# A change to a kernel

A Trainium2 kernel in raw Bass. Each change is traced through the code before it is run; then its result is given, and at the end why.

## The inputs

From the reference program:

~~~python
kernel_name = 'mk_recurrent_d2_jaxref_r8_0a98ec'
~~~

The reference program's inputs, by name, type and shape:

~~~text
L0_attn_x: float32 [4, 512, 256]
L0_attn_wq: float32 [256, 2048]
L0_attn_wk: float32 [256, 512]
L0_attn_wv: float32 [256, 64]
L0_attn_wo: float32 [256, 256]
L0_ffn_w_gate_up: float32 [2048, 256]
L0_ffn_w_proj: float32 [256, 1024]
L1_attn_Wq: float32 [256, 256]
L1_attn_bq: float32 [256]
L1_attn_Wk: float32 [256, 256]
L1_attn_bk: float32 [256]
L1_attn_Wv: float32 [256, 256]
L1_attn_bv: float32 [256]
L1_attn_Wo: float32 [256, 256]
L1_attn_bo: float32 [256]
L1_ffn_W0: float32 [1024, 256]
L1_ffn_bias0: float32 [1024]
L1_ffn_W1: float32 [256, 1024]
L1_ffn_bias1: float32 [256]
~~~

## The kernel

This version passes the check below. Parts that the changes do not touch are left out, as marked.

~~~python
import numpy as np
import concourse.bass as bass
from concourse import mybir
from contextlib import ExitStack
F32 = mybir.dt.float32
F32R = mybir.dt.float32r
BF16 = mybir.dt.bfloat16
F16 = mybir.dt.float16
ALU = mybir.AluOpType
ACT = mybir.ActivationFunctionType
AX = mybir.AxisListType
P = 128
B, SEQ, DIM = 4, 512, 256
TT = SEQ // P
DC = DIM // P
EPS = 1e-5
NH, NKV, DQK, DV = 16, 4, 128, 16
REP = NH // NKV
WIN, FRONT = 64, 32
SCALE0 = 1.0 / float(np.sqrt(np.float32(DQK)))
WKEYS = WIN + P
UNIT_W = WKEYS + FRONT
MASKED = -1e30
SLOT = 32
DVE1 = DV + 1
HID = 1024
HC = HID // P
GS = 64
EPS_RMS = float(np.finfo(np.float32).eps)
HD = 16
GH = 4
# ... lines 32 to 34 left out
MROW = DATA_ROWS
RSQRT = 13
# ... lines 37 to 39 left out
        self.sem, self.per = sem, per
    def at(self, b, count):
        return b * self.per + count
# ... lines 43 to 64 left out
def build(nc, A, out):
    ctx = ExitStack()
    with ctx:
        def sb(name, shape, dt=F32):
            return ctx.enter_context(nc.sbuf_tensor(name, shape, dt))
        def sem(name):
# ... lines 71 to 88 stand in the diff
        bo_bc = sb("bo_bc", [P, DIM])
        b1_bc = sb("b1_bc", [P, DIM])
# ... lines 91 to 95 left out
        identb = sb("identb", [P, P], BF16)
# ... lines 97 to 112 stand in the diff
        rden = sb("rden", [P, S16])
        Qr = sb("Qr", [P, 2, GH, SEQ], F32R)
        Kr = sb("Kr", [P, 2, GH, SEQ], F32R)
        mx1 = sb("mx1", [P, 2, 4 * GH])
        nm1 = sb("nm1", [P, 2, 4 * GH])
# ... lines 118 to 124 stand in the diff
        region = sb("region", [P, REGION])
        def cut(at, *dims):
            n = int(np.prod(dims))
            names = "abcd"[:len(dims)]
            v = region[:, at:at + n]
            if len(dims) == 1:
                return v
            return v.rearrange(f"p ({' '.join(names)}) -> p {' '.join(names)}",
                               **{c: d for c, d in zip(names, dims)})
# ... lines 134 to 136 left out
        Sm = cut(SM_AT, 2, REP, UNIT_W)
        PT = cut(PT_AT, 2, 2, SEQ)
# ... lines 139 to 161 stand in the diff
        jobs = misc_jobs()
        at = {name: n for n, name in enumerate(jobs)}
# ... lines 164 to 166 left out
        L0T = NKV * (2 * TT - 1)
# ... lines 168 to 174 stand in the diff
        m_loaded = [sig(f"m_loaded{k}", 2 * 32) for k in range(2)]
# ... lines 176 to 188 stand in the diff
        swap_done = sig("swap_done", 2 * 5 * NKV)
        sin_done = sig("sin_done", 5 * NKV)
        rope_done = sig("rope_done", 5 * NKV)
# ... lines 192 to 206 left out
        g_ready = sig("g_ready", 2 * TT)
# ... lines 208 to 218 stand in the diff
        mrlo_ready = sig("mrlo_ready", NG)
        p1_ready = sig("p1_ready", 4 * NH)
# ... lines 221 to 237 stand in the diff
                "up": lambda: [(h_ready, n + 1)],
# ... lines 239 to 247 left out
        def misc(name):
            return m_bank[at[name] % 3]
        def misc_take(pe, b, name):
            n = at[name] - 3
            for signal, count in released(jobs[n]):
                if n >= 0:
                    pe.wait_ge(signal.sem, signal.at(b, count))
                elif b > 0:
                    pe.wait_ge(signal.sem, signal.at(b - 1, count))
        def misc_done(ins, name):
            ins.then_inc(misc_full.sem, 1)
        def misc_wait(eng, b, name):
            eng.wait_ge(misc_full.sem, misc_full.at(b, at[name] + 1))
# ... lines 261 to 282 stand in the diff
                sp.dma_start(scratch[j], stage.bitcast(F32)).then_inc(spilled.sem, 16)
            def deal(b, g):
                sp.wait_ge(spilled.sem, spilled.at(b, 16 * (g // 2 + 1)))
                if g >= 2 or b:
                    sp.wait_ge(o_full.sem, o_full.at(b, NKV + g - 1 if g >= 2 else 0))
# ... lines 288 to 294 left out
            def max_rows(b, g):
                sp.wait_ge(mrhi_ready.sem, mrhi_ready.at(b, g + 1))
                sp.wait_ge(mrlo_ready.sem, mrlo_ready.at(b, g + 1))
                for part in range(2):
                    row = MROW + part
                    sp.dma_start(Qr[row:row + 1, g % 2, :, :].bitcast(F32)
                                 .rearrange("o h (t c) -> o (h t) c", c=P), mr[:, part, :].bitcast(F32)).then_inc(m_loaded[g % 2].sem, 16)
            def store(b, t):
# ... lines 303 to 331 stand in the diff
                spill(b, 1)
# ... lines 333 to 339 left out
            for k in range(2):
                sp.wait_ge(out_stored[k].sem, out_stored[k].at(B // 2, 0))
        @block.gpsimd
        def _(pool):
            def chunks(ap):
                return ap.rearrange("(c p) n -> p c n", p=P)
# ... lines 346 to 353 stand in the diff
                g, i = r // 5, r % 5
                dst = kT[:, g % 2, :] if i == 0 else qT[:, g % 2, i - 1, :]
# ... lines 356 to 359 left out
                pool.wait_ge(cos_done.sem, cos_done.at(b, r + 1))
                nc.gpsimd.tensor_tensor(dst, dst, sw[:, r % 2, :], ALU.add)\
                    .then_inc(rope_done.sem, 1)
            def squares(b, i):
# ... lines 364 to 369 left out
                nc.gpsimd.tensor_tensor(sq[:, 0, :], H[:, i, :], H[:, i, :], ALU.mult)\
                    .then_inc(sq_step.sem, 1)
# ... lines 372 to 377 stand in the diff
                    rotate(b, r)
                for s in range(NKV * TT):
                    for r in rope_at(s):
                        rotate(b, r)
                    if s % 2 == 1:
# ... lines 383 to 389 stand in the diff
                act.dma_start(dst[:, :], A[src]).then_inc(w_loaded, 16)
# ... lines 391 to 416 stand in the diff
                    act.wait_ge(rope_done.sem, rope_done.at(b, max(r - 1, 0)))
                src = misc(("rope", r))
# ... lines 419 to 441 left out
            def high_part(b, j):
# ... lines 443 to 447 left out
                if j % 2 == 0:
                    src = src.rearrange("p (q s) -> p q s", s=S16)
                    dst = dst.rearrange("p (s q) -> p q s", s=S16)
                nc.scalar.activation(dst, src, ACT.Identity, bias=bqk_sb[:, j:j + 1])\
                    .then_inc(hi_ready.sem, 1)
            for b in range(B):
# ... lines 454 to 459 stand in the diff
                for s in range(NKV * TT + 1):
# ... lines 461 to 467 left out
                    if s >= 1:
# ... lines 469 to 475 stand in the diff
                high_part(b, 1)
                for i in range(HC):
                    if i == 4:
# ... lines 479 to 487 stand in the diff
                    nc.scalar.activation(mr[:, 0, :], misc(("mt", g))[0:4 * GH, 0:P], ACT.Copy)\
                        .then_inc(mrhi_ready.sem, 1)
                max_high(0)
                for g in range(NG):
                    for i in range(4 * GH):
                        n = 4 * GH * g + i
                        act.wait_ge(t_full.sem, t_full.at(b, L0T + n + 1))
                        nc.scalar.activation(P1[:, n % 8, :], t_bank[n % 2][:, :], ACT.Exp, scale=SCALE1)\
                            .then_inc(p1_ready.sem, 1)
# ... lines 497 to 525 stand in the diff
                    name = ("xt", layer, c)
                    misc_take(pe, b, name)
                    for t in range(TT):
                        mm = nc.tensor.transpose(misc(name)[:, t * P:(t + 1) * P],
                                                 xn[:, t, c * P:(c + 1) * P], ident[:, :])
                    misc_done(mm, name)
                pe.wait_ge(xnT_ready.sem, xnT_ready.at(b, (layer + 1) * DC))
            def product(b, name, lhs, width=SEQ):
                misc_take(pe, b, name)
                for c in range(DC):
                    mm = nc.tensor.matmul(misc(name)[:, 0:width], lhs(c), xnT[:, c, :],
                                          start=(c == 0), stop=(c == DC - 1))
# ... lines 538 to 548 stand in the diff
                w = NKV * DV
# ... lines 550 to 618 left out
            def token_rows(b, name, lhs, rhs, n, first=None):
                misc_take(pe, b, name)
                if first:
                    first()
                for c in range(n):
                    mm = nc.tensor.matmul(misc(name)[:, 0:DIM], lhs(c), rhs(c),
                                          start=(c == 0), stop=(c == n - 1))
                misc_done(mm, name)
            for b in range(B):
# ... lines 628 to 637 stand in the diff
                rope_job(b, 3)
# ... lines 639 to 655 left out
                pe.wait_ge(h_ready.sem, h_ready.at(b, HC))
                for t in range(TT):
                    rows = slice(t * P, (t + 1) * P)
# ... lines 659 to 661 left out
                pe.wait_ge(ot_ready.sem, ot_ready.at(b, NKV))
# ... lines 663 to 668 stand in the diff
                    product(b, ("qk", j), lambda c: w[:, c, (j // 2) * P:(j // 2 + 1) * P])
                qk_job(0)
                qk_job(1)
                for j in range(2):
                    misc_take(pe, b, ("v1", j))
                    for t in range(2):
                        tok = (2 * j + t) * P
                        for c in range(DC):
                            mm = nc.tensor.matmul(misc(("v1", j))[:, t * DIM:(t + 1) * DIM],
# ... lines 678 to 680 left out
                pe.wait_ge(x16_ready.sem, x16_ready.at(b, DC))
# ... lines 682 to 690 stand in the diff
                qk_job(2)
                qk_job(3)
                def scores1(g, i):
# ... lines 694 to 697 left out
                    else:
                        pe.wait_ge(mx0_done.sem, mx0_done.at(b, NKV * TT * REP))
# ... lines 700 to 735 left out
                for g in range(NG):
                    pe.wait_ge(m_loaded[g % 2].sem, m_loaded[g % 2].at(b, 32 * (g // 2) + 32))
                    LAG, LATE = 3, 4
                    for i in range(4 * GH + LATE):
# ... lines 740 to 746 left out
                        if LAG <= i < 4 * GH + LAG:
# ... lines 748 to 756 stand in the diff
                    token_rows(b, ("wo1", t), lambda c: Y[:, c, rows], lambda c: wo1_sb[:, c, :], 2)
        @block.vector
        def _(dve):
            nc.vector.memset(ones_rows, 1.0).then_inc(const_set, 1)
            nc.vector.memset(ones1[:, :], 1.0).then_inc(const_set, 1)
# ... lines 762 to 796 stand in the diff
                y, ints = rstd[:, :], lambda ap: ap.bitcast(mybir.dt.int32)
# ... lines 798 to 812 left out
            def layernorm(b, layer):
# ... lines 814 to 820 left out
                dve.wait_ge(ln_step.sem, ln_step.at(b, base + TT))
                for t in range(TT):
                    nc.vector.bn_aggr(meanvar[:, t, :], stats[:, t, :]).then_inc(ln_step.sem, 1)
                dve.wait_ge(ln_step.sem, ln_step.at(b, base + 2 * TT))
                rsqrt(meanvar[:, :, 1], 1.0, EPS, ln_step, b, base + 2 * TT)
                if b or layer:
                    dve.wait_ge(xnT_ready.sem, xnT_ready.at(b, layer * DC))
                for t in range(TT):
# ... lines 829 to 834 stand in the diff
                    .rearrange("p (t g d) -> p t g d", g=NKV, d=DV)
                nc.vector.tensor_copy(V0[:, 0:TT, :, 0:DV], src[:, 0:TT]).then_inc(v0_ready.sem, 1)
                m = UNIT_W - P
                nc.vector.tensor_copy(V0[0:m, TT:, :, 0:DV], src[0:m, TT:]).then_inc(v0_ready.sem, 1)
            def times_cos(b, r):
                g, i = r // 5, r % 5
                dst = kT[:, g % 2, :] if i == 0 else qT[:, g % 2, i - 1, :]
                misc_wait(dve, b, ("rope", r))
                nc.vector.tensor_tensor(dst, misc(("rope", r))[:, :], cos_sb[:, :], ALU.mult)\
# ... lines 844 to 868 left out
                nc.vector.tensor_tensor(H[:, i, :], misc(("up", i))[:, :], th[:, i % 2, :], ALU.mult)\
# ... lines 870 to 884 left out
            def outputs1(b, g):
                v = turn_outputs(b, NKV + g)[:, :, 0:HD].rearrange("p (k s) d -> p k s d", k=2)
                dst = Tn[:, :, :, g * 8:(g + 1) * 8].rearrange("p k d s -> p k s d")
                r = rden[:, :].rearrange("p (k s) -> p k s", k=2).unsqueeze(3)\
# ... lines 889 to 894 stand in the diff
            def add_residual(b, t, sg_count, done):
                dve.wait_ge(sg_step.sem, sg_step.at(b, sg_count))
                x = X[:, b % 2, t, :]
                nc.vector.scalar_tensor_tensor(out=x, in0=F[:, t, :], scalar=0.5, in1=x,
# ... lines 899 to 907 stand in the diff
# ... lines 908 to 920 left out
                for t in range(TT):
                    src = misc(("proj", t))
                    misc_wait(dve, b, ("proj", t))
# ... lines 924 to 927 left out
                for t in range(TT):
                    gate_of(b, 0, t, F[:, t, :])
# ... lines 930 to 945 stand in the diff
                    src, hi, lo = misc(("qk", j))[:, :], stage[:, j % 2, 0, :], stage[:, j % 2, 1, :]
                    if j % 2 == 0:
                        src = src.rearrange("p (q s) -> p q s", s=S16)
# ... lines 949 to 955 left out
                for j in range(2):
                    misc_wait(dve, b, ("v1", j))
                    src = misc(("v1", j))[:, :].rearrange("p (t h d) -> p t h d", t=2, d=HD)
                    bias = bv_bc[:, :].rearrange("p (h d) -> p h d", d=HD).unsqueeze(1)\
# ... lines 960 to 970 stand in the diff
                    n = 4 * GH * g + i
# ... lines 972 to 974 left out
                def negate_max(g):
                    dve.wait_ge(mx1_done.sem, mx1_done.at(b, 4 * GH * (g + 1)))
                    nc.vector.tensor_scalar(nm1[:, g % 2, :], mx1[:, g % 2, :], -1.0, None, ALU.mult)\
                        .then_inc(nm1_ready.sem, 1)
                    misc_wait(dve, b, ("mt", g))
                    dve.wait_ge(mrhi_ready.sem, mrhi_ready.at(b, g + 1))
                    nc.vector.tensor_tensor(mr[:, 1, :], misc(("mt", g))[0:4 * GH, 0:P], mr[:, 0, :],
# ... lines 982 to 990 stand in the diff
                        for i in range(4 * GH):
# ... lines 992 to 1001 left out
                    misc_wait(dve, b, ("down", g))
                    nc.vector.tensor_tensor(e16[:, g, 0:DIM], misc(("down", g))[:, 0:DIM], b1_bc[:, :],
                                            ALU.add).then_inc(e_ready.sem, 1)
                    gate_of(b, 1, g, e16[:, g, 0:DIM])
                dve.wait_ge(g_ready.sem, g_ready.at(b, 2 * TT))
                for t in range(TT):
                    misc_wait(dve, b, ("wo1", t))
# ... lines 1009 to 1015 stand in the diff
    inv = 1.0 / 10000.0 ** (np.arange(0, DQK, 2)[:DQK // 2].astype(np.float32) / DQK)
# ... lines 1017 to 1028 left out
def kernel(L0_attn_x, L0_attn_wq, L0_attn_wk, L0_attn_wv, L0_attn_wo, L0_ffn_w_gate_up, L0_ffn_w_proj,
           L1_attn_Wq, L1_attn_bq, L1_attn_Wk, L1_attn_bk, L1_attn_Wv, L1_attn_bv, L1_attn_Wo, L1_attn_bo,
           L1_ffn_W0, L1_ffn_bias0, L1_ffn_W1, L1_ffn_bias1):
    import concourse.bacc as bacc
# ... lines 1033 to 1046 stand in the diff
        "bqk": np.stack([bq[0], bk[0], bq[1], bk[1]], axis=1),
# ... lines 1048 to 1052 left out
    arrays, A = {}, {}
# ... lines 1054 to 1056 left out
        A[name] = nc.dram_tensor("in_" + name, a.shape, mybir.dt.from_np(a.dtype), kind="ExternalInput").ap()
# ... lines 1058 to 1061 left out
~~~

## The check

Each version is built for the chip and then run in the instruction-level simulator with its race detector on. The run must end, and the outputs must be finite and agree with the reference within bounds. A version can fail by a data race, a semaphore race, a deadlock, NaN or inf, wrong values, a read of memory that it has not written, or a refusal by the build. The simulator fills memory that was never written with NaN and refuses most reads of bytes that still belong to an earlier tile. The race detector takes semaphore waits and drains, with what follows from them, as order. Queue order serves between TensorE's matmuls and transposes, except in the row-tile case below; on another engine it does not order a compute instruction's write after an earlier compute instruction's read, whatever the distance. It also counts as data races, when nothing orders them, two engines on one PSUM bank and 32-partition quadrant, reads included; two matmuls from different row tiles of one tiling mode into one bank and quadrant; and two Pool instructions in which different Q7 cores both read or both write the same 16 partitions, the cores being counted from each operand's start partition. A wait on an engine's compute instruction covers its earlier compute instructions. Most reads of SBUF or PSUM bytes last written under another tensor's name are refused, padding included.

## Change 1, to the kernel above

~~~diff
--- before.py
+++ after.py
@@ -71,18 +71,17 @@
             return ctx.enter_context(nc.semaphore(name))
         def sig(name, per):
             return Signal(sem(name), per)
-        wq_sb = sb("wq_sb", [P, 2, DC, REP * DQK])
-        wk_sb = sb("wk_sb", [P, DC, NKV * DQK])
+        wrope = sb("wrope", [P, 5, DC, DQK])
         wv_sb = sb("wv_sb", [P, DC, NKV * DV])
         wo0_sb = sb("wo0_sb", [P, NKV, DIM])
-        wguT = sb("wguT", [P, DC, 2 * HID])
+        wguT = sb("wguT", [P, DC, 2 * HID], F32R)
         wpT = sb("wpT", [P, HC, DIM])
         w1q_sb = sb("w1q_sb", [P, DC, DIM])
         w1k_sb = sb("w1k_sb", [P, DC, DIM])
         w1v_sb = sb("w1v_sb", [P, DC, DIM])
         wo1_sb = sb("wo1_sb", [P, 2, DIM])
-        w0T_sb = sb("w0T_sb", [P, DC, HID])
-        w1T_sb = sb("w1T_sb", [P, HC, DIM])
+        w0T = sb("w0T", [P, 3, DC, HID], BF16)
+        w1T = sb("w1T", [P, 3, HC, DIM], BF16)
         bqk_sb = sb("bqk_sb", [P, 4])
         b0_sb = sb("b0_sb", [P, HC])
         bv_bc = sb("bv_bc", [P, DIM])
@@ -97,16 +96,15 @@
         ones1 = sb("ones1", [P, 1])
         X = sb("X", [P, 2, TT, DIM])
         xnT = sb("xnT", [P, DC, SEQ])
+        xnT_hi = sb("xnT_hi", [P, DC, SEQ], F32R)
+        xnT_lo = sb("xnT_lo", [P, DC, SEQ], F32R)
         stats = sb("stats", [P, TT, 6])
         meanvar = sb("meanvar", [P, TT, 2])
         rstd = sb("rstd", [P, TT])
         newton = sb("newton", [P, 3, TT])
-        F = sb("F", [P, TT, DIM])
-        TE = sb("TE", [P, TT, DIM])
         H = sb("H", [P, HC, SEQ])
         th = sb("th", [P, 2, SEQ])
-        ones_rows = TE[0:2, 0:2, :].rearrange("p a b -> p (a b)")
-        d16 = th[:, :, :].bitcast(F16)
+        H16 = H[:, :, :].bitcast(F16)
         V0 = sb("V0", [P, 2 * TT - 1, NKV, DVE1])
         V1 = sb("V1", [P, TT, NH, DVE1])
         o_turned = sb("o_turned", [P, SEQ])
@@ -118,7 +116,6 @@
         mr = sb("mr", [4 * GH, 2, P], F32R)
         mx0 = sb("mx0", [P, 2, REP])
         nb0 = sb("nb0", [P, 2, REP])
-        e16 = F[:, :, :].bitcast(F16)
         KT_AT, Q_AT, SW_AT, SM_AT, PT_AT = 0, 1024, 5120, 6144, 7936
         OT_AT, SQ_AT = 9984, 12032
         REGION = 13056
@@ -139,23 +136,29 @@
         xn = cut(OT_AT, TT, DIM)
         OT0 = cut(OT_AT, NKV, SEQ)
         sq = cut(SQ_AT, 2, SEQ)
+        F = cut(SQ_AT, TT, DIM)
+        TE0 = cut(KT_AT, TT, DIM)
         P1 = cut(0, 8, SEQ)
         Tn = cut(4096, 2, HD, GH * (S16 // 2))
         Y = cut(5120, 2, SEQ)
-        x16 = cut(6144, DC, SEQ)
-        x16h = cut(7168, SEQ).bitcast(F16).rearrange("p (c n) -> p c n", c=DC)
+        x16 = cut(6144, SEQ).bitcast(F16).rearrange("p (c n) -> p c n", c=DC)
+        TE1 = cut(11008, TT, DIM)
+        e16 = F.bitcast(F16)
         stage = cut(7680, 2, 2, SEQ).bitcast(F32R)
         WCOL = 2 * HID * DIM // P + DIM * HID // P
-        QTR = 2048
-        wraw = cut(0, QTR)
-        tern_b = cut(2048, QTR // 2).bitcast(BF16)
-        tern_a = cut(3072, QTR // 2).bitcast(BF16)
-        tern_s = cut(4096, QTR // 2).bitcast(BF16)
-        tern_m = cut(5120, QTR // 2).bitcast(BF16)
-        tern_q = cut(6144, WCOL // 2).bitcast(BF16)
-        tsum = cut(9216, QTR // GS)
-        tthr = cut(9248, QTR // GS)
-        tscl = cut(9280, QTR // GS // 2).bitcast(BF16)
+        PIECE = 1024
+        NGU, NPIECE = 2 * HID * DIM // P // PIECE, WCOL // PIECE
+        PG = PIECE // GS
+        tern_raw = [cut(11008 + 1024 * (i % 2), PIECE) for i in range(NGU)]
+        tern_raw += [X[:, 1, :, :].rearrange("p t d -> p (t d)"), H[:, 6:8, :].rearrange("p c n -> p (c n)")]
+        tern_w, tern_a, tern_s = (
+            [cut(base + 512 * n, PIECE // 2).bitcast(BF16) for base in (6144, 7936)] for n in range(3))
+        tern_q = H[:, 0:6, :].rearrange("p c n -> p (c n)").bitcast(BF16)
+        tsum = [cut(7680 + 40 * i, PG) for i in range(NPIECE)]
+        tthr = [cut(7696 + 40 * i, PG) for i in range(NPIECE)]
+        tscl = [cut(7712 + 40 * i, PG // 2).bitcast(BF16) for i in range(NPIECE)]
+        ones_rows = cut(9480, SEQ)[0:2]
+        fraw = cut(11008, 2048)
         scratch = nc.dram_tensor("scratch", (2, P, 2, 2, SEQ), F32, kind="Internal").ap()
         bank = [ctx.enter_context(nc.psum_tensor(f"bank{i}", [P, 512], F32)) for i in range(8)]
         s_bank, t_bank, o_bank, m_bank = bank[0:2], bank[2:4], bank[4], bank[5:8]
@@ -168,7 +171,7 @@
         t_full = sig("t_full", L0T + L1S)
         o_full = sig("o_full", NKV + NG)
         x_loaded = [sig(f"x_loaded{k}", 16) for k in range(2)]
-        wq_loaded = [sig(f"wq_loaded{k}", 32) for k in range(2)]
+        wrope_loaded = [sig(f"wrope_loaded{k}", 16 * NKV) for k in range(5)]
         NDEAL = 8
         spilled = sig("spilled", 32)
         dealt = [sig(f"dealt{k}", 2 * 16 * NDEAL) for k in range(2)]
@@ -176,13 +179,16 @@
         out_stored = [sig(f"out_stored{k}", 16 * TT) for k in range(2)]
         w_loaded = sem("w_loaded")
         w1_loaded = sem("w1_loaded")
-        tern_loaded = sem("tern_loaded")
+        tern_loaded = [sem(f"tern_loaded{i}") for i in range(NPIECE)]
+        fraw_loaded = sem("fraw_loaded")
         kr_ones = sem("kr_ones")
         const_set = sem("const_set")
         ln_step = sig("ln_step", 2 * (2 * TT + RSQRT))
         xn_ready = sig("xn_ready", 2 * TT)
         x1_ready = sig("x1_ready", TT)
         x2_ready = sig("x2_ready", TT)
+        xhi_ready = sig("xhi_ready", DC)
+        xlo_ready = sig("xlo_ready", DC)
         xnT_ready = sig("xnT_ready", 2 * DC)
         v0_ready = sig("v0_ready", 2)
         cos_done = sig("cos_done", 5 * NKV)
@@ -208,11 +214,9 @@
         sg_step = sig("sg_step", 3 * TT)
         hi_ready = sig("hi_ready", 4)
         lo_ready = sig("lo_ready", 4)
-        x16h_done = sig("x16h_done", DC)
         x16_ready = sig("x16_ready", DC)
         v1_ready = sig("v1_ready", 2)
         gelu_done = sig("gelu_done", HC)
-        d_ready = sig("d_ready", HC)
         mx1_done = sig("mx1_done", 4 * NH)
         nm1_ready = sig("nm1_ready", NG)
         mrhi_ready = sig("mrhi_ready", NG)
@@ -221,17 +225,18 @@
         e_ready = sig("e_ready", TT)
         y_ready = sig("y_ready", 2)
         wt_full, wt_freed = sem("wt_full"), sem("wt_freed")
-        tern_step = sem("tern_step")
         tern_act = sem("tern_act")
-        tern_chain = sem("tern_chain")
-        tern_ready = sem("tern_ready")
-        N_W, N_W1 = 14, 6
-        NQ = WCOL // QTR
-        N_TERN = NQ
+        tern_scaled = sem("tern_scaled")
+        tern_marked = sem("tern_marked")
+        tern_step = [sem("tern_dve"), sem("tern_pool")]
+        tern_ready = [sem("tern_gu"), sem("tern_p")]
+        f_part = sem("f_part")
+        f_part_act = sem("f_part_act")
+        N_W, N_W1 = 13, 4
         def released(name):
             kind, n = name[0], name[-1]
             return {
-                "xt": lambda: [(xnT_ready, name[1] * DC + n + 1)],
+                "xt": lambda: [(xnT_ready, DC + n + 1) if name[1] else (xlo_ready, n + 1)],
                 "v0": lambda: [(v0_ready, 2)],
                 "rope": lambda: [(swap_done, 2 * n + 2)],
                 "gate": lambda: [(gate_done, n + 1)],
@@ -261,22 +266,28 @@
         def t_index(u, second):
             g, t = u // TT, u % TT
             return g * (2 * TT - 1) + (2 * t - 1 + second if t else 0)
+        TERN_ACT_ORDER = [0, 4, 1, 5, 2, 3]
+        def grouped(ap):
+            return ap.rearrange("p (g e) -> p g e", e=GS)
+        def spread(ap):
+            return ap.unsqueeze(2).broadcast_to([P, PG, GS])
         block = ctx.enter_context(nc.Block())
         @block.sync
         def _(sp):
             def load_x(b):
+                if b == 1:
+                    sp.wait_ge(tern_act, 3 * NPIECE)
                 if b >= 2:
                     sp.wait_ge(out_stored[b % 2].sem, out_stored[b % 2].at(b // 2, 0))
                 sp.dma_start(X[:, b % 2], A["x"][b].rearrange("(t p) d -> p t d", p=P))\
                     .then_inc(x_loaded[b % 2].sem, 16)
-            def load_wq(b, g):
-                if g >= 2:
-                    sp.wait_ge(rope_done.sem, rope_done.at(b, 5 * (g - 1)))
+            def load_wrope(b, r):
+                if r >= 5:
+                    sp.wait_ge(cos_done.sem, cos_done.at(b, r - 4))
                 elif b:
-                    sp.wait_ge(rope_done.sem, rope_done.at(b - 1, 5 * (g + 3)))
-                sp.dma_start(wq_sb[:, g % 2],
-                             A["wq"].rearrange("(c p) n -> p c n", p=P)[:, :, g * REP * DQK:(g + 1) * REP * DQK])\
-                    .then_inc(wq_loaded[g % 2].sem, 16)
+                    sp.wait_ge(cos_done.sem, cos_done.at(b - 1, 5 * NKV + r - 4))
+                sp.dma_start(wrope[:, r % 5], A["wrope"][r].rearrange("(c p) n -> p c n", p=P))\
+                    .then_inc(wrope_loaded[r % 5].sem, 16)
             def spill(b, j):
                 sp.wait_ge(hi_ready.sem, hi_ready.at(b, 2 * j + 2))
                 sp.wait_ge(lo_ready.sem, lo_ready.at(b, 2 * j + 2))
@@ -303,29 +314,45 @@
                 sp.wait_ge(x2_ready.sem, x2_ready.at(b, t + 1))
                 sp.dma_start(out[b, t * P:(t + 1) * P, :], X[:, b % 2, t, :])\
                     .then_inc(out_stored[b % 2].sem, 16)
+            def load_piece(i):
+                rows = PIECE // DIM
+                if i < NGU:
+                    if i >= 2:
+                        sp.wait_ge(tern_act, 3 * TERN_ACT_ORDER.index(i - 2) + 1)
+                    src = A["wgu"].rearrange("(r p) d -> p r d", p=P)[:, i * rows:(i + 1) * rows, :]
+                else:
+                    src = A["wp"].rearrange("(r p) d -> p r d", p=P)[:, i - NGU:i - NGU + 1, :]
+                sp.dma_start(tern_raw[i].rearrange("p (r d) -> p r d", d=src.shape[2]), src)\
+                    .then_inc(tern_loaded[i], 16)
+            def load_ffn1(n):
+                if n == 0:
+                    sp.wait_ge(tern_act, 3 * NPIECE)
+                else:
+                    sp.wait_ge(f_part, 2)
+                src = A["w0T" if n == 0 else "w1T"].rearrange("(c p) n -> p c n", p=P)
+                sp.dma_start(fraw.rearrange("p (c n) -> p c n", n=src.shape[2]), src).then_inc(fraw_loaded, 16)
             load_x(0)
-            for i in range(NQ):
-                if i >= 1:
-                    sp.wait_ge(tern_ready, i)
-                if i < 2:
-                    src = A["wgu"].rearrange("(r p) d -> p r d", p=P)[:, i * 8:(i + 1) * 8, :]
-                else:
-                    src = A["wp"].rearrange("(r p) d -> p r d", p=P)
-                sp.dma_start(wraw.rearrange("p (r d) -> p r d", d=src.shape[2]), src)\
-                    .then_inc(tern_loaded, 16)
+            load_piece(0)
+            load_piece(1)
+            load_piece(4)
+            for r in range(5):
+                load_wrope(0, r)
+            load_piece(5)
+            load_piece(2)
+            load_piece(3)
+            load_ffn1(0)
+            load_ffn1(1)
             sp.wait_ge(const_set, 7)
             for k in range(2):
                 for h in range(GH):
                     sp.dma_start(Kr[MROW:MROW + 2, k, h, :].bitcast(F32), ones_rows).then_inc(kr_ones, 16)
-            load_wq(0, 0)
-            load_wq(0, 1)
             for b in range(B):
-                load_wq(b, 2)
-                load_wq(b, 3)
+                for r in range(5, 5 * NKV):
+                    load_wrope(b, r)
                 if b + 1 < B:
                     load_x(b + 1)
-                    load_wq(b + 1, 0)
-                    load_wq(b + 1, 1)
+                    for r in range(5):
+                        load_wrope(b + 1, r)
                 spill(b, 0)
                 deal(b, 0)
                 deal(b, 1)
@@ -346,8 +373,6 @@
             for dst, src in ((w1q_sb, "w1q"), (w1k_sb, "w1k"), (w1v_sb, "w1v")):
                 pool.dma_start(dst[:, :, :], chunks(A[src])).then_inc(w1_loaded, 16)
             pool.dma_start(wo1_sb[:, :, :], chunks(A["wo1"])).then_inc(w1_loaded, 16)
-            pool.dma_start(w0T_sb[:, :, :], chunks(A["w0T"])).then_inc(w1_loaded, 16)
-            pool.dma_start(w1T_sb[:, :, :], chunks(A["w1T"])).then_inc(w1_loaded, 16)
             nc.gpsimd.memset(Qr[:, :, :, :].bitcast(F32), 0.0).then_inc(const_set, 1)
             nc.gpsimd.memset(Kr[:, :, :, :].bitcast(F32), 0.0).then_inc(const_set, 1)
             def rotate(b, r):
@@ -372,6 +397,18 @@
                 pool.wait_ge(sq_step.sem, sq_step.at(b, 2 * i))
                 add = nc.gpsimd.tensor_tensor(sq[:, 1, :], sq[:, 1, :], sq[:, 0, :], ALU.add)
                 add.then_inc((sq_ready if i == HC - 1 else sq_step).sem, 1)
+            for i in range(NGU, NPIECE):
+                w, a, s = tern_w[1], tern_a[1], tern_s[1]
+                pool.wait_ge(tern_act, 3 * TERN_ACT_ORDER.index(i) + 3)
+                pool.wait_ge(tern_marked, i - NGU + 1)
+                q = tern_q[:, i * PIECE:(i + 1) * PIECE]
+                for n, (out_, in0, in1, op) in enumerate((
+                        (a, a, s, ALU.mult),
+                        (grouped(a), grouped(a), spread(tscl[i]), ALU.mult),
+                        (a, a, w, ALU.subtract))):
+                    nc.gpsimd.tensor_tensor(out_, in0, in1, op).then_inc(tern_step[1], 1)
+                    pool.wait_ge(tern_step[1], 3 * (i - NGU) + n + 1)
+                nc.gpsimd.tensor_tensor(q, w, a, ALU.add).then_inc(tern_ready[1], 1)
             pool.wait_ge(w_loaded, 16 * N_W)
             for b in range(B):
                 for r in range(5):
@@ -383,7 +420,7 @@
                         squares(b, s // 2)
         @block.scalar
         def _(act):
-            for dst, src in ((wk_sb, "wk"), (wv_sb, "wv"), (wo0_sb, "wo0")):
+            for dst, src in ((wv_sb, "wv"), (wo0_sb, "wo0")):
                 act.dma_start(dst[:, :, :], A[src].rearrange("(c p) n -> p c n", p=P)).then_inc(w_loaded, 16)
             for dst, src in ((cos_sb, "cos"), (sin_sb, "sin"), (mask_first, "mask_first"),
                              (mask_rest, "mask_rest"), (ident, "ident"), (bqk_sb, "bqk"), (b0_sb, "b0")):
@@ -391,26 +428,42 @@
             act.dma_start(identb[:, :], A["identb"]).then_inc(w_loaded, 16)
             for dst, src in ((bv_bc, "bv"), (bo_bc, "bo"), (b1_bc, "b1")):
                 act.dma_start(dst[:, :], A[src].partition_broadcast(P)).then_inc(w_loaded, 16)
-            for i in range(NQ):
-                act.wait_ge(tern_step, 6 * i + 1)
-                nc.scalar.activation(tern_a[:, :], tern_b[:, :], ACT.Abs).then_inc(tern_act, 1)
-                nc.scalar.activation(tern_s[:, :], tern_b[:, :], ACT.Sign).then_inc(tern_act, 1)
-            for n in range(WCOL // 512):
+            for n, i in enumerate(TERN_ACT_ORDER):
+                own = i >= NGU
+                act.wait_ge(tern_loaded[i], 16)
+                if own and n > 1:
+                    act.wait_ge(tern_ready[1], i - NGU)
+                elif not own and i:
+                    act.wait_ge(tern_ready[0], i)
+                nc.scalar.activation(tern_w[own], tern_raw[i], ACT.Copy).then_inc(tern_act, 1)
+                act.wait_ge(tern_act, 3 * n + 1)
+                nc.scalar.activation(tern_a[own], tern_w[own], ACT.Abs).then_inc(tern_act, 1)
+                nc.scalar.activation(tern_s[own], tern_w[own], ACT.Sign).then_inc(tern_act, 1)
+            def turned_weights(n):
                 act.wait_ge(wt_full, n + 1)
                 src = t_bank[n % 2][:, 0:256].bitcast(BF16)
                 if n < 8:
-                    dst = wguT[:, n // 4, (n % 4) * 512:(n % 4) * 512 + 512]
+                    dst = wguT[:, n % 2, (n // 2) * 512:(n // 2) * 512 + 512]
                 else:
                     j = n - 8
                     dst = wpT[:, 2 * j:2 * j + 2, :]
                     src = src.rearrange("p (c n) -> p c n", c=2)
                 nc.scalar.activation(dst, src, ACT.Copy).then_inc(wt_freed, 1)
+            def split_ffn1(n):
+                parts = (w0T, w1T)[n][:, :, :, :].rearrange("p k a b -> p k (a b)")
+                act.wait_ge(fraw_loaded, 16 * (n + 1))
+                nc.scalar.activation(parts[:, 0, :], fraw, ACT.Copy).then_inc(f_part_act, 1)
+                act.wait_ge(f_part, 2 * n + 1)
+                nc.scalar.activation(parts[:, 1, :], fraw, ACT.Copy).then_inc(f_part_act, 1)
             def xnT_copies(b, layer):
                 for c in range(DC):
                     name = ("xt", layer, c)
                     misc_wait(act, b, name)
                     nc.scalar.activation(xnT[:, c, :], misc(name)[:, :], ACT.Copy)\
                         .then_inc(xnT_ready.sem, 1)
+                    if layer == 0:
+                        nc.scalar.activation(xnT_hi[:, c, :], misc(name)[:, :], ACT.Copy)\
+                            .then_inc(xhi_ready.sem, 1)
             def swap(b, r):
                 act.wait_ge(cos_done.sem, cos_done.at(b, r + 1))
                 if b or r >= 2:
@@ -454,6 +507,11 @@
                 xnT_copies(b, 0)
                 swap(b, 0)
                 swap(b, 1)
+                if b == 0:
+                    for n in range(WCOL // 512):
+                        turned_weights(n)
+                    split_ffn1(0)
+                    split_ffn1(1)
                 half_tanh(b, 0)
                 for r in range(2, 5):
                     swap(b, r)
@@ -469,7 +527,7 @@
                         second_blocks(b, s - 1)
                 for t in range(TT):
                     act.wait_ge(f_ready.sem, f_ready.at(b, t + 1))
-                    nc.scalar.activation(TE[:, t, :], F[:, t, :], ACT.Tanh, scale=0.5)\
+                    nc.scalar.activation(TE0[:, t, :], F[:, t, :], ACT.Tanh, scale=0.5)\
                         .then_inc(te_ready.sem, 1)
                 xnT_copies(b, 1)
                 high_part(b, 0)
@@ -479,9 +537,7 @@
                         high_part(b, 2)
                         high_part(b, 3)
                     misc_wait(act, b, ("dup", i))
-                    if b or i >= 2:
-                        act.wait_ge(d_ready.sem, d_ready.at(b, max(i - 1, 0)))
-                    nc.scalar.activation(d16[:, i % 2, 0:SEQ], misc(("dup", i))[:, :], ACT.Gelu,
+                    nc.scalar.activation(H16[:, i, 0:SEQ], misc(("dup", i))[:, :], ACT.Gelu,
                                          bias=b0_sb[:, i:i + 1]).then_inc(gelu_done.sem, 1)
                 def max_high(g):
                     misc_wait(act, b, ("mt", g))
@@ -497,29 +553,31 @@
                     if g + 1 < NG:
                         max_high(g + 1)
                     act.wait_ge(e_ready.sem, e_ready.at(b, g + 1))
-                    nc.scalar.activation(TE[:, g, :], e16[:, g, 0:DIM], ACT.Tanh, scale=0.5)\
+                    nc.scalar.activation(TE1[:, g, :], e16[:, g, 0:DIM], ACT.Tanh, scale=0.5)\
                         .then_inc(te_ready.sem, 1)
         @block.tensor
         def _(pe):
             pe.wait_ge(w_loaded, 16 * N_W)
-            pe.wait_ge(w1_loaded, 16 * N_W1)
-            pe.wait_ge(tern_ready, NQ)
-            for n in range(WCOL // 512):
-                if n >= 2:
-                    pe.wait_ge(wt_freed, n - 1)
-                dst = t_bank[n % 2][:, 0:256].bitcast(BF16)
-                for j in range(4):
+            pe.wait_ge(const_set, 7)
+            def turn_weights():
+                for n in range(WCOL // 512):
                     if n < 8:
-                        row = (n % 4) * 4 + j
-                        src = tern_q[:, row * DIM + (n // 4) * P:row * DIM + (n // 4) * P + P]
+                        pe.wait_ge(tern_ready[0], n // 2 + 1)
                     else:
-                        at = 2 * HID * DIM // P + (j % 2) * HID + (2 * (n - 8) + j // 2) * P
-                        src = tern_q[:, at:at + P]
-                    mm = nc.tensor.transpose(dst[:, j * P:(j + 1) * P], src, identb[:, :])
-                mm.then_inc(wt_full, 1)
-            pe.wait_ge(wt_freed, WCOL // 512)
-            pe.wait_ge(const_set, 7)
-            pe.wait_ge(kr_ones, 16 * 2 * GH)
+                        pe.wait_ge(tern_ready[1], NPIECE - NGU)
+                    if n >= 2:
+                        pe.wait_ge(wt_freed, n - 1)
+                    dst = t_bank[n % 2][:, 0:256].bitcast(BF16)
+                    for j in range(4):
+                        if n < 8:
+                            row = (n // 2) * 4 + j
+                            src = tern_q[:, row * DIM + (n % 2) * P:row * DIM + (n % 2) * P + P]
+                        else:
+                            at_ = 2 * HID * DIM // P + (j % 2) * HID + (2 * (n - 8) + j // 2) * P
+                            src = tern_q[:, at_:at_ + P]
+                        mm = nc.tensor.transpose(dst[:, j * P:(j + 1) * P], src, identb[:, :])
+                    mm.then_inc(wt_full, 1)
+                pe.wait_ge(wt_freed, WCOL // 512)
             def turn_rows(b, layer):
                 pe.wait_ge(xn_ready.sem, xn_ready.at(b, (layer + 1) * TT))
                 for c in range(DC):
@@ -538,11 +596,8 @@
                 misc_done(mm, name)
             def rope_job(b, r):
                 g, i = r // 5, r % 5
-                if i == 0:
-                    pe.wait_ge(wq_loaded[g % 2].sem, wq_loaded[g % 2].at(b, 16 * (g // 2) + 16))
-                    product(b, ("rope", r), lambda c: wk_sb[:, c, g * DQK:(g + 1) * DQK])
-                else:
-                    product(b, ("rope", r), lambda c: wq_sb[:, g % 2, c, (i - 1) * DQK:i * DQK])
+                pe.wait_ge(wrope_loaded[i].sem, wrope_loaded[i].at(b, 16 * (g + 1)))
+                product(b, ("rope", r), lambda c: wrope[:, i, c, :])
             def values0(b):
                 name = ("v0",)
                 misc_take(pe, b, name)
@@ -628,10 +683,17 @@
                 turn_rows(b, 0)
                 values0(b)
                 def ffn_job(kind, i):
-                    col = (kind == "up") * HID + i * P
-                    product(b, (kind, i), lambda c: wguT[:, c, col:col + P])
+                    name, col = (kind, i), (kind == "up") * HID + i * P
+                    misc_take(pe, b, name)
+                    for n, (part, c) in enumerate((part, c) for part in (xnT_hi, xnT_lo) for c in range(DC)):
+                        mm = nc.tensor.matmul(misc(name)[:, :], wguT[:, c, col:col + P], part[:, c, :],
+                                              start=(n == 0), stop=(n == 2 * DC - 1))
+                    misc_done(mm, name)
                 rope_job(b, 0)
                 rope_job(b, 1)
+                if b == 0:
+                    turn_weights()
+                pe.wait_ge(xlo_ready.sem, xlo_ready.at(b, DC))
                 ffn_job("gate", 0)
                 rope_job(b, 2)
                 ffn_job("up", 0)
@@ -663,6 +725,11 @@
                 for t in range(TT):
                     rows = slice(t * P, (t + 1) * P)
                     token_rows(b, ("wo0", t), lambda g: OT0[:, g, rows], lambda g: wo0_sb[:, g, :], NKV)
+                if b == 0:
+                    pe.wait_ge(w1_loaded, 16 * N_W1)
+                    pe.wait_ge(f_part, 4)
+                    pe.wait_ge(f_part_act, 4)
+                    pe.wait_ge(kr_ones, 16 * 2 * GH)
                 turn_rows(b, 1)
                 def qk_job(j):
                     w = (w1q_sb, w1k_sb)[j % 2]
@@ -682,9 +749,9 @@
                 def up1_job(i):
                     name = ("dup", i)
                     misc_take(pe, b, name)
-                    for c in range(DC):
-                        mm = nc.tensor.matmul(misc(name)[:, :], w0T_sb[:, c, i * P:(i + 1) * P],
-                                              x16[:, c, :], start=(c == 0), stop=(c == DC - 1))
+                    for n, (k, c) in enumerate((k, c) for k in range(3) for c in range(DC)):
+                        mm = nc.tensor.matmul(misc(name)[:, :], w0T[:, k, c, i * P:(i + 1) * P],
+                                              x16[:, c, :], start=(n == 0), stop=(n == 3 * DC - 1))
                     misc_done(mm, name)
                 for i in range(4):
                     up1_job(i)
@@ -748,9 +815,9 @@
                             attend1(g, i - LAG)
                     if g + 1 < NG:
                         turn_max(g + 1)
-                    pe.wait_ge(d_ready.sem, d_ready.at(b, HC))
-                    rows = slice(g * P, (g + 1) * P)
-                    token_rows(b, ("down", g), lambda c: H[:, c, rows], lambda c: w1T_sb[:, c, :], HC)
+                    pe.wait_ge(gelu_done.sem, gelu_done.at(b, HC))
+                    token_rows(b, ("down", g), lambda n: H16[:, n % HC, g * P:(g + 1) * P],
+                               lambda n: w1T[:, n // HC, n % HC, :], 3 * HC)
                 pe.wait_ge(y_ready.sem, y_ready.at(b, 2))
                 for t in range(TT):
                     rows = slice(t * P, (t + 1) * P)
@@ -762,35 +829,42 @@
             nc.vector.memset(V0[:, :, :, DV:DVE1], 1.0).then_inc(const_set, 1)
             nc.vector.memset(V1[:, :, :, HD:DVE1], 1.0).then_inc(const_set, 1)
             nc.vector.memset(o_bank[:, :], 0.0).then_inc(const_set, 1)
-            steps = [0]
-            def step(ins):
-                steps[0] += 1
-                ins.then_inc(tern_step, 1)
-                dve.wait_ge(tern_step, steps[0])
-            def grouped(ap):
-                return ap.rearrange("p (g e) -> p g e", e=GS)
-            def spread(ap):
-                return ap.unsqueeze(2).broadcast_to([P, QTR // GS, GS])
-            for i in range(NQ):
-                dve.wait_ge(tern_loaded, 16 * (i + 1))
-                if i:
-                    dve.wait_ge(tern_act, 2 * i)
-                step(nc.vector.tensor_copy(tern_b[:, :], wraw[:, :]))
-                dve.wait_ge(tern_act, 2 * i + 2)
-                step(nc.vector.tensor_reduce(tsum[:, :], grouped(tern_a[:, :]), AX.X, ALU.add))
-                step(nc.vector.tensor_scalar(tscl[:, :], tsum[:, :], 1.0 / GS, None, ALU.mult))
-                step(nc.vector.tensor_scalar(tscl[:, :], tscl[:, :], 1e-8, None, ALU.max))
-                step(nc.vector.tensor_scalar(tthr[:, :], tscl[:, :], 257.0 / 512.0, None, ALU.mult))
-                step(nc.vector.tensor_tensor(grouped(tern_m[:, :]), grouped(tern_a[:, :]),
-                                             spread(tthr[:, :]), ALU.is_gt))
-                q = tern_q[:, i * QTR:(i + 1) * QTR]
+            def scales(i):
+                n = TERN_ACT_ORDER.index(i)
+                dve.wait_ge(tern_act, 3 * n + 3)
+                for k, link in enumerate((
+                        lambda: nc.vector.tensor_reduce(tsum[i], grouped(tern_a[i >= NGU]), AX.X, ALU.add),
+                        lambda: nc.vector.tensor_scalar(tscl[i], tsum[i], 1.0 / GS, None, ALU.mult),
+                        lambda: nc.vector.tensor_scalar(tscl[i], tscl[i], 1e-8, None, ALU.max),
+                        lambda: nc.vector.tensor_scalar(tthr[i], tscl[i], 257.0 / 512.0, None, ALU.mult))):
+                    link().then_inc(tern_scaled, 1)
+                    dve.wait_ge(tern_scaled, 4 * n + k + 1)
+            def quantise(i):
+                w, a, s = tern_w[0], tern_a[0], tern_s[0]
+                q = tern_q[:, i * PIECE:(i + 1) * PIECE]
                 for n, (out_, in0, in1, op) in enumerate((
-                        (tern_m[:, :], tern_m[:, :], tern_s[:, :], ALU.mult),
-                        (grouped(tern_m[:, :]), grouped(tern_m[:, :]), spread(tscl[:, :]), ALU.mult),
-                        (tern_m[:, :], tern_m[:, :], tern_b[:, :], ALU.subtract))):
-                    nc.vector.tensor_tensor(out_, in0, in1, op).then_inc(tern_chain, 1)
-                    dve.wait_ge(tern_chain, 3 * i + n + 1)
-                nc.vector.tensor_tensor(q, tern_b[:, :], tern_m[:, :], ALU.add).then_inc(tern_ready, 1)
+                        (grouped(a), grouped(a), spread(tthr[i]), ALU.is_gt),
+                        (a, a, s, ALU.mult),
+                        (grouped(a), grouped(a), spread(tscl[i]), ALU.mult),
+                        (a, a, w, ALU.subtract))):
+                    nc.vector.tensor_tensor(out_, in0, in1, op).then_inc(tern_step[0], 1)
+                    dve.wait_ge(tern_step[0], 4 * i + n + 1)
+                nc.vector.tensor_tensor(q, w, a, ALU.add).then_inc(tern_ready[0], 1)
+            def ternary():
+                for i in TERN_ACT_ORDER:
+                    scales(i)
+                    if i < NGU:
+                        quantise(i)
+                    else:
+                        a = grouped(tern_a[1])
+                        nc.vector.tensor_tensor(a, a, spread(tthr[i]), ALU.is_gt).then_inc(tern_marked, 1)
+            def split_ffn1(n):
+                parts = (w0T, w1T)[n][:, :, :, :].rearrange("p k a b -> p k (a b)")
+                dve.wait_ge(f_part_act, 2 * n + 1)
+                nc.vector.tensor_tensor(fraw, fraw, parts[:, 0, :], ALU.subtract).then_inc(f_part, 1)
+                dve.wait_ge(f_part_act, 2 * n + 2)
+                dve.wait_ge(f_part, 2 * n + 1)
+                nc.vector.tensor_tensor(parts[:, 2, :], fraw, parts[:, 1, :], ALU.subtract).then_inc(f_part, 1)
             dve.wait_ge(w_loaded, 16 * N_W)
             def rsqrt(src, scale, eps, signal, b, base):
                 v, h, a = (newton[:, n, :] for n in range(3))
@@ -829,6 +903,12 @@
                     nc.vector.tensor_scalar(xn[:, t, :], X[:, k, t, :], meanvar[:, t, 0:1],
                                             rstd[:, t:t + 1], ALU.subtract, ALU.mult)\
                         .then_inc(xn_ready.sem, 1)
+            def low_rows(b):
+                for c in range(DC):
+                    misc_wait(dve, b, ("xt", 0, c))
+                    dve.wait_ge(xhi_ready.sem, xhi_ready.at(b, c + 1))
+                    nc.vector.tensor_tensor(xnT_lo[:, c, :], misc(("xt", 0, c))[:, :], xnT_hi[:, c, :],
+                                            ALU.subtract).then_inc(xlo_ready.sem, 1)
             def values0(b):
                 misc_wait(dve, b, ("v0",))
                 src = misc(("v0",))[:, 0:(2 * TT - 1) * NKV * DV]\
@@ -889,6 +969,7 @@
                     .broadcast_to([P, 2, S16 // 2, HD])
                 nc.vector.tensor_tensor(dst, v, r, ALU.mult).then_inc(o_step.sem, 1)
             def gate_of(b, layer, t, f):
+                TE = (TE0, TE1)[layer]
                 dve.wait_ge(te_ready.sem, te_ready.at(b, layer * TT + t + 1))
                 nc.vector.scalar_tensor_tensor(out=TE[:, t, :], in0=TE[:, t, :], scalar=1.0, in1=f,
                                                op0=ALU.add, op1=ALU.mult).then_inc(g_ready.sem, 1)
@@ -899,9 +980,14 @@
                                                op0=ALU.mult, op1=ALU.add).then_inc(done.sem, 1)
             layernorm(0, 0)
             for b in range(B):
+                low_rows(b)
                 values0(b)
                 times_cos(b, 0)
                 times_cos(b, 1)
+                if b == 0:
+                    ternary()
+                    split_ffn1(0)
+                    split_ffn1(1)
                 gate(b, 0)
                 times_cos(b, 2)
                 times_up(b, 0)
@@ -930,16 +1016,13 @@
                 for t in range(TT):
                     misc_wait(dve, b, ("wo0", t))
                     dve.wait_ge(g_ready.sem, g_ready.at(b, t + 1))
-                    nc.vector.tensor_tensor(F[:, t, :], misc(("wo0", t))[:, 0:DIM], TE[:, t, :], ALU.mult)\
+                    nc.vector.tensor_tensor(F[:, t, :], misc(("wo0", t))[:, 0:DIM], TE0[:, t, :], ALU.mult)\
                         .then_inc(sg_step.sem, 1)
                     add_residual(b, t, t + 1, x1_ready)
                 layernorm(b, 1)
                 for c in range(DC):
                     dve.wait_ge(xnT_ready.sem, xnT_ready.at(b, DC + c + 1))
-                    nc.vector.tensor_copy(x16h[:, c, :], xnT[:, c, :]).then_inc(x16h_done.sem, 1)
-                for c in range(DC):
-                    dve.wait_ge(x16h_done.sem, x16h_done.at(b, c + 1))
-                    nc.vector.tensor_copy(x16[:, c, :], x16h[:, c, :]).then_inc(x16_ready.sem, 1)
+                    nc.vector.tensor_copy(x16[:, c, :], xnT[:, c, :]).then_inc(x16_ready.sem, 1)
                 def low_part(j):
                     misc_wait(dve, b, ("qk", j))
                     dve.wait_ge(hi_ready.sem, hi_ready.at(b, j + 1))
@@ -960,11 +1043,6 @@
                         .broadcast_to([P, 2, NH, HD])
                     nc.vector.tensor_tensor(V1[:, 2 * j:2 * j + 2, :, 0:HD], src, bias, ALU.add)\
                         .then_inc(v1_ready.sem, 1)
-                def keep16(i):
-                    dve.wait_ge(gelu_done.sem, gelu_done.at(b, i + 1))
-                    nc.vector.tensor_copy(H[:, i, :], d16[:, i % 2, 0:SEQ]).then_inc(d_ready.sem, 1)
-                for i in range(4):
-                    keep16(i)
                 low_part(2)
                 low_part(3)
                 def maxima(g, i):
@@ -982,9 +1060,6 @@
                                             ALU.subtract).then_inc(mrlo_ready.sem, 1)
                 for i in range(4 * GH):
                     maxima(0, i)
-                    if i % 4 == 0 and i:
-                        keep16(3 + i // 4)
-                keep16(HC - 1)
                 negate_max(0)
                 for g in range(NG):
                     if g + 1 < NG:
@@ -1009,7 +1084,7 @@
                     nc.vector.tensor_tensor(F[:, t, :], misc(("wo1", t))[:, 0:DIM], bo_bc[:, :], ALU.add)\
                         .then_inc(sg_step.sem, 1)
                     dve.wait_ge(sg_step.sem, sg_step.at(b, TT + 2 * t + 1))
-                    nc.vector.tensor_tensor(F[:, t, :], F[:, t, :], TE[:, t, :], ALU.mult)\
+                    nc.vector.tensor_tensor(F[:, t, :], F[:, t, :], TE1[:, t, :], ALU.mult)\
                         .then_inc(sg_step.sem, 1)
                     add_residual(b, t, TT + 2 * t + 2, x2_ready)
 def constants():
@@ -1033,14 +1108,16 @@
     import ml_dtypes
     from concourse.bass_utils import run_bass_kernel_spmd
     def halves(w):
-        w = np.asarray(w)
-        return np.ascontiguousarray(w.reshape(DIM, -1, DQK // 2, 2).transpose(0, 1, 3, 2).reshape(DIM, -1))
+        return np.asarray(w).reshape(DIM, -1, DQK // 2, 2).transpose(1, 0, 3, 2).reshape(-1, DIM, DQK)
+    rope_weights = np.concatenate([halves(L0_attn_wk)[:, None],
+                                   halves(L0_attn_wq).reshape(NKV, REP, DIM, DQK)], axis=1)
+    rope_weights = rope_weights.reshape(5 * NKV, DIM, DQK)
     wo0 = np.zeros((NKV, REP, SLOT, DIM), np.float32)
     wo0[:, :, :DV] = np.asarray(L0_attn_wo).reshape(NKV, REP, DV, DIM)
     wo1 = np.asarray(L1_attn_Wo).reshape(2, S16 // 2, NG, GH, DIM).transpose(0, 3, 2, 1, 4)
     bq, bk = (np.asarray(v).reshape(2, P) for v in (L1_attn_bq, L1_attn_bk))
     data = {
-        "x": L0_attn_x, "wq": halves(L0_attn_wq), "wk": halves(L0_attn_wk), "wv": L0_attn_wv,
+        "x": L0_attn_x, "wrope": rope_weights, "wv": L0_attn_wv,
         "wo0": wo0.reshape(NKV * P, DIM), "wgu": L0_ffn_w_gate_up, "wp": L0_ffn_w_proj,
         "w1q": L1_attn_Wq, "w1k": L1_attn_Wk, "w1v": L1_attn_Wv, "wo1": wo1.reshape(DIM, DIM),
         "w0T": np.asarray(L1_ffn_W0).T, "w1T": np.asarray(L1_ffn_W1).T,
~~~

### Trace

1. Hunks in order.
   - Buffers: `wrope` (5 slots) replaces `wq_sb`/`wk_sb`. `wguT` becomes F32R. `w0T`/`w1T` become three BF16 parts each. `xnT_hi`/`xnT_lo` are new. `F` and `TE` become `F`, `TE0`, `TE1` inside `region`. `H16` aliases `H`.
   - Region cuts: ternary pieces of 1024 columns, with raws at 11008/12032, in `X[:, 1]` and in `H[:, 6:8]`. `tern_q` is in `H[:, 0:6]`, `ones_rows` at 9480, `fraw` at 11008.
   - Semaphores: `wrope_loaded`, a list `tern_loaded`, `fraw_loaded`, `xhi_ready`, `xlo_ready`, `tern_scaled`, `tern_marked`, the lists `tern_step` and `tern_ready`, `f_part`, `f_part_act`. `N_W` 14 to 13, `N_W1` 6 to 4. The release of `("xt", 0, c)` becomes `xlo_ready`.
   - Sync: `load_piece`, `load_wrope`, `load_ffn1`, and the Kr ones after them.
   - Pool: two weight loads go, and the tail of pieces 4 and 5 comes in.
   - ACT: a new ternary loop, `turned_weights`, `split_ffn1`, and hi copies in `xnT_copies`.
   - PE: `turn_weights` moves into b = 0; FFN products use hi/lo and three-part weights.
   - DVE: `scales`, `quantise`, `ternary`, `low_rows`, `split_ffn1`; the `keep16` work goes.
   - Host: `rope_weights`.

2. Piece arithmetic. WCOL = 2·1024·256/128 + 256·1024/128 = 4096 + 2048 = 6144. `NGU` = 4, `NPIECE` = 6, PG = 16. `tern_q` needs 6144 bf16 elements, that is 3072 fp32 columns, and `H[:, 0:6]` is 6·512 = 3072. Both sets of triplets fit: 6144 to 7680 and 7936 to 9472. The last scale slot ends at 7712 + 200 + 8 = 7920, below 7936. Sizes agree.

3. DMA counts. ACT issues `wv_sb`, `wo0_sb`, seven constants, `identb` and three broadcasts: 2 + 7 + 1 + 3 = 13 = `N_W`. Pool issues three weights and `wo1`: 4 = `N_W1`. `f_part` reaches 4 over two calls of DVE's `split_ffn1`, and `f_part_act` reaches 4 over ACT's. These totals match PE's waits.

4. Sync order for raw loads. Pieces 0, 1 and 4 need nothing. The five `load_wrope(0, r)` need nothing at b = 0. Piece 5 (`i - 2` is not tested for i ≥ 4) needs nothing. Piece 2 waits `tern_act` ≥ 3·0 + 1 = 1, which is the Copy of piece 0 that empties its raw. Piece 3 waits 3·2 + 1 = 7, the Copy of piece 1. So Sync stops at piece 3 until ACT reaches its third trip.

5. ACT's ternary loop, by hand. `for n, i in enumerate(TERN_ACT_ORDER):` stands at the block's level, straight after the broadcast DMAs and inside no function, so ACT runs all six trips before `for b in range(B)`.
   - n = 0, i = 0: `own` is false and i is 0, so only `tern_loaded[0]` is waited. `tern_act` reaches 3.
   - n = 1, i = 4: `own` is true and n > 1 is false, so only `tern_loaded[4]`. `tern_act` reaches 6.
   - n = 2, i = 1: `elif not own and i: act.wait_ge(tern_ready[0], i)` demands `tern_ready[0]` ≥ 1.
   
   Who raises that? Only the last line of DVE's `quantise`, called only from `ternary()`.

6. When does DVE reach `ternary()`? Its order is memsets, `layernorm(0, 0)`, then at b = 0 `low_rows(b)`, `values0(b)`, `times_cos(b, 0)`, `times_cos(b, 1)`, and then `if b == 0: ternary()`. So `quantise(0)` lies behind `low_rows(0)`. The first trip there is `misc_wait(dve, b, ("xt", 0, c))`, then `dve.wait_ge(xhi_ready.sem, xhi_ready.at(b, c + 1))`, that is `xhi_ready` ≥ 1.

7. Who raises `xhi_ready`? The only increment is in ACT's `xnT_copies` for layer 0, called as `xnT_copies(b, 0)` within ACT's b loop. That call lies behind trip n = 2 of the loop in step 5. The cycle is:
   - ACT waits `tern_ready[0]` ≥ 1, which DVE's `quantise(0)` gives.
   - DVE waits `xhi_ready` ≥ 1, which ACT's `xnT_copies(0, 0)` gives.

   Could either be met from elsewhere? Pool raises only `tern_ready[1]`, `tern_step[1]` and its own signals. PE raises neither. ACT's queue is strict FIFO in the Trainium skill's ScalarE/VectorE queue rule, and a sequencer wait precedes everything behind it, so ACT cannot skip to the copies. DVE's queue likewise.

8. Could DVE avoid the wait at b = 0? `at(0, 1)` is 0·2 + 1 = 1, so it is a real wait on a semaphore that stands at 0. The other engines follow: PE is stopped by its `xnT_ready` wait at the end of `turn_rows(0, 0)`; Pool waits `tern_act` ≥ 6 (met), then `tern_marked` ≥ 1, which DVE's `ternary` gives; Sync waits `tern_act` ≥ 7. Nothing outside the cycle can release it, on any schedule.

9. Places further on, briefly. `ones_rows` = 9480 to 9992, while `xn` begins at `OT_AT` = 9984. `layernorm(0, 0)` overwrites its last 8 columns after the memset, and the Kr DMAs, issued after `f_part` ≥ 2, would read the changed values. It also lies under `PT` (7936 to 9984), and `kr_ones` is awaited only by PE before `turn_rows(b, 1)`; whether anything orders `PT`'s writers after these DMAs depends on left-out lines. Both would matter later, but those DMAs stand behind Sync's blocked wait.

10. Is an earlier race likely before the stall? Accesses there are `layernorm`, the first two ACT trips, PE's transposes in `turn_rows(0, 0)`, the constant memsets and loads. `X[:, 1]` and `H[:, 6:8]` are written by Sync before any batch use, and `load_x(1)` waits `tern_act` ≥ 18. The raw at 11008 begins exactly where `xn` ends. No conflict shows up there.

11. Weighing. The cycle of steps 5 to 7 is met in the first batch, on every schedule, before the damaged `ones_rows` is ever read. The forecast is a run that never ends, with ACT stopped on `tern_ready[0]` and DVE on `xhi_ready`.

Verdict before the run: it deadlocks (chance of passing: 2 in 100).

### Result

The version deadlocked.

~~~text
DeadlockException: Deadlock detected!
simulate(): machine quiescent with 48 timeline(s) still parked — deadlock:
  core 0 I-1117: parked on SemWait { wait: SyncWait { sync_type: semaphore, id: 177, ant_name: Some("tern_gu"), wait_mode: sem_ge_imm, wait_value: Some(1), wait_reg: None }, receive_overhead_ns: 8 }
  core 0 I-2771: parked on SemWait { wait: SyncWait { sync_type: semaphore, id: 135, ant_name: Some("xnT_ready"), wait_mode: sem_ge_imm, wait_value: Some(2), wait_reg: None }, receive_overhead_ns: 29 }
[cut]
~~~

## Trying a fix

Steps 5 to 7 found this cycle. I-1117 waits for `tern_gu` (`tern_ready[0]`) at 1; I-2771 is PE's `xnT_ready` wait for 2. Running `ternary()` before `low_rows(0)` breaks it. Step 9's `ones_rows` also needs start 9472, and PE's `kr_ones` wait must precede attention.

~~~diff
--- before.py
+++ after.py
@@ -158,5 +158,5 @@
         tthr = [cut(7696 + 40 * i, PG) for i in range(NPIECE)]
         tscl = [cut(7712 + 40 * i, PG // 2).bitcast(BF16) for i in range(NPIECE)]
-        ones_rows = cut(9480, SEQ)[0:2]
+        ones_rows = cut(9472, SEQ)[0:2]
         fraw = cut(11008, 2048)
         scratch = nc.dram_tensor("scratch", (2, P, 2, 2, SEQ), F32, kind="Internal").ap()
@@ -694,4 +694,5 @@
                 if b == 0:
                     turn_weights()
+                    pe.wait_ge(kr_ones, 16 * 2 * GH)
                 pe.wait_ge(xlo_ready.sem, xlo_ready.at(b, DC))
                 ffn_job("gate", 0)
@@ -730,5 +731,4 @@
                     pe.wait_ge(f_part, 4)
                     pe.wait_ge(f_part_act, 4)
-                    pe.wait_ge(kr_ones, 16 * 2 * GH)
                 turn_rows(b, 1)
                 def qk_job(j):
@@ -980,4 +980,5 @@
                                                op0=ALU.mult, op1=ALU.add).then_inc(done.sem, 1)
             layernorm(0, 0)
+            ternary()
             for b in range(B):
                 low_rows(b)
@@ -986,5 +987,4 @@
                 times_cos(b, 1)
                 if b == 0:
-                    ternary()
                     split_ffn1(0)
                     split_ffn1(1)
~~~

The ternary stage then needs only the raw loads, ACT, DVE and Pool. `ones_rows` fits exactly between 9472 and 9984, and PE's earlier `kr_ones` wait likely orders its DMA reads before the `PT` writes. That wait closes no cycle, since Sync needs `f_part` at 2, which follows the transposes PE has already issued. The new `F`, `TE0` and `H16` overlaps rest partly on left-out lines, and later faults may have been hidden. Chance of passing: 72 in 100.

The patched version passed the check.

The run confirms that the patched version ends with agreeing outputs; it was not run on a chip. The patch cures the cycle, but gives up having batch 0's `low_rows`, `values0` and first rotary work ahead of `ternary()`. The 9472 hunk and the `kr_ones` hunk were not tested alone. "must precede attention" guesses at the left-out `PT` writers: no run showed that they lacked order without it.

## Why change 1 failed

The rule comes from the code: each engine runs its own stream in order, so a wait must not depend on something behind another engine's wait that only an instruction behind the first wait can meet.

Before the change ACT's loop stood in the same place. DVE's ternary loop then ran before `layernorm(0, 0)`, with nothing of ACT's batch work in front of it, which protected these lines.

A chip would hang too: these are semaphore waits that nothing can meet, an unsatisfiable dependency of the kind the Trainium skill's hang page names.

The trace in hindsight. The forecast was right. Steps 5 to 7 decided it, and the message matches steps 5 and 8. Step 9's second fault is real by arithmetic: `ones_rows` ended eight columns past `OT_AT`, with the Kr copies queued behind `f_part` ≥ 2. Its effect was not run. The patched version has no such overlap: `cut(9472, SEQ)` ends at 9984. Step 9 left the order of `PT`'s writers against those copies to left-out lines; neither the deadlock nor the passing run settles whether the earlier `kr_ones` wait was needed.

To carry over. When set-up work on one engine is moved into the first batch, check that no other engine's wait on it stands ahead of what the batch work in front of the set-up needs from that other engine; walk each stream in order to its first blocked wait.
